# First full version of a pre-norm layer: rotary causal attention, then an eight-expert top-2 feed-forward, in three hand-synchronised blocks

A Trainium2 kernel in raw Bass, reviewed for correctness before it was run.

## The reference

~~~python
import numpy as np
import jax
import jax.numpy as jnp
def _softmax(x, axis=-1):
    return jax.nn.softmax(x, axis=axis)
def _gelu(x):
    return jax.nn.gelu(x, approximate=True)
def _silu(x):
    return jax.nn.silu(x)
def _sigmoid(x):
    return jax.nn.sigmoid(x)
def _layernorm(x, axis=-1, eps=1e-05):
    m = jnp.mean(x, axis=axis, keepdims=True)
    v = jnp.var(x, axis=axis, keepdims=True)
    return (x - m) / jnp.sqrt(v + eps)
def _scatter_add(tgt, idx, src, axis=0):
    return tgt.at[idx].add(src)
def _segment_sum(src, seg, n):
    return jax.ops.segment_sum(src, seg, n)
kernel_name = 'mk_seq_preln_d1_jaxref_r4_a92396'
def setup_inputs(seed: int=0):
    np.random.seed(seed)
    _w = jnp.asarray
    def _L0_attn_setup():
        import jax, jax.numpy as jnp
        import numpy as np
        B, N, D = (4, 512, 256)
        H = 16
        HD = D // H
        SCALE = 1.0 / HD
        NEG = -10000.0
        THETA = 10000.0
        def _rope(t):
            d, n = (t.shape[-1], t.shape[-2])
            inv_freq = 1.0 / THETA ** (jnp.arange(0, d, 2, dtype=jnp.float32) / d)
            ang = jnp.arange(n, dtype=jnp.float32)[:, None] * inv_freq[None, :]
            cos = jnp.repeat(jnp.cos(ang), 2, axis=-1)
            sin = jnp.repeat(jnp.sin(ang), 2, axis=-1)
            x1, x2 = (t[..., ::2], t[..., 1::2])
            rot = jnp.stack([-x2, x1], axis=-1).reshape(t.shape)
            return t * cos + rot * sin
        key = jax.random.key(seed)
        ks = jax.random.split(key, 6)
        s = (1.0 / D) ** 0.5
        return {'x': jax.random.normal(ks[0], (B, N, D), jnp.float32), 'Wq': jax.random.normal(ks[1], (D, D), jnp.float32) * s, 'Wk': jax.random.normal(ks[2], (D, D), jnp.float32) * s, 'Wv': jax.random.normal(ks[3], (D, D), jnp.float32) * s, 'Wo': jax.random.normal(ks[4], (D, D), jnp.float32) * s, 'bo': jnp.zeros((D,), jnp.float32)}
    _L0_attn_in = _L0_attn_setup()
    def _L0_ffn_setup():
        import jax, jax.numpy as jnp
        import numpy as np
        D_MODEL = 256
        D_FF = 1024
        N_EXPERTS = 8
        D_EXPERT = D_FF // N_EXPERTS
        TOP_K = 2
        LB_WEIGHT = 0.01
        B, S = (4, 512)
        def _top_k_softmax(logits, k):
            vals, _ = jax.lax.top_k(logits, k)
            thresh = vals[..., -1:]
            masked = jnp.where(logits >= thresh, logits, -jnp.inf)
            return jax.nn.softmax(masked, axis=-1)
        key = jax.random.key(seed)
        ks = jax.random.split(key, 8)
        x = jax.random.normal(ks[0], (B, S, D_MODEL), dtype=jnp.float32)
        w1 = jax.random.normal(ks[1], (N_EXPERTS, D_MODEL, D_EXPERT), dtype=jnp.float32) * (1.0 / np.sqrt(D_MODEL))
        b1 = jnp.zeros((N_EXPERTS, D_EXPERT), dtype=jnp.float32)
        w2 = jax.random.normal(ks[2], (N_EXPERTS, D_EXPERT, D_MODEL), dtype=jnp.float32) * (1.0 / np.sqrt(D_EXPERT))
        b2 = jnp.zeros((N_EXPERTS, D_MODEL), dtype=jnp.float32)
        centroids = jax.random.normal(ks[3], (N_EXPERTS, D_MODEL), dtype=jnp.float32) * 0.02
        w_route = jax.random.normal(ks[4], (N_EXPERTS, D_MODEL), dtype=jnp.float32) * (1.0 / np.sqrt(D_MODEL))
        return {'x': x, 'w1': w1, 'b1': b1, 'w2': w2, 'b2': b2, 'centroids': centroids, 'w_route': w_route}
    _L0_ffn_in = _L0_ffn_setup()
    _d = {'L0_attn_x': _L0_attn_in['x'], 'L0_attn_Wq': _L0_attn_in['Wq'], 'L0_attn_Wk': _L0_attn_in['Wk'], 'L0_attn_Wv': _L0_attn_in['Wv'], 'L0_attn_Wo': _L0_attn_in['Wo'], 'L0_attn_bo': _L0_attn_in['bo'], 'L0_ffn_w1': _L0_ffn_in['w1'], 'L0_ffn_b1': _L0_ffn_in['b1'], 'L0_ffn_w2': _L0_ffn_in['w2'], 'L0_ffn_b2': _L0_ffn_in['b2'], 'L0_ffn_centroids': _L0_ffn_in['centroids'], 'L0_ffn_w_route': _L0_ffn_in['w_route']}
    _x0 = _d['L0_attn_x']
    _d['L0_attn_x'] = jax.random.normal(jax.random.fold_in(jax.random.key(seed), 1), (4, 2048, 256), dtype=_x0.dtype)
    del _x0
    return _d
def reference(L0_attn_x, L0_attn_Wq, L0_attn_Wk, L0_attn_Wv, L0_attn_Wo, L0_attn_bo, L0_ffn_w1, L0_ffn_b1, L0_ffn_w2, L0_ffn_b2, L0_ffn_centroids, L0_ffn_w_route):
    def _L0_attn_ref(x, Wq, Wk, Wv, Wo, bo):
        import jax, jax.numpy as jnp
        import numpy as np
        B, N, D = (4, 512, 256)
        H = 16
        HD = D // H
        SCALE = 1.0 / HD
        NEG = -10000.0
        THETA = 10000.0
        def _rope(t):
            d, n = (t.shape[-1], t.shape[-2])
            inv_freq = 1.0 / THETA ** (jnp.arange(0, d, 2, dtype=jnp.float32) / d)
            ang = jnp.arange(n, dtype=jnp.float32)[:, None] * inv_freq[None, :]
            cos = jnp.repeat(jnp.cos(ang), 2, axis=-1)
            sin = jnp.repeat(jnp.sin(ang), 2, axis=-1)
            x1, x2 = (t[..., ::2], t[..., 1::2])
            rot = jnp.stack([-x2, x1], axis=-1).reshape(t.shape)
            return t * cos + rot * sin
        b, n, _ = x.shape
        q = (x @ Wq.T).reshape(b, n, H, HD).transpose(0, 2, 1, 3)
        k = (x @ Wk.T).reshape(b, n, H, HD).transpose(0, 2, 1, 3)
        v = (x @ Wv.T).reshape(b, n, H, HD).transpose(0, 2, 1, 3)
        q = _rope(q)
        k = _rope(k)
        i = jnp.arange(n)
        add_mask = jnp.where(i[:, None] >= i[None, :], 0.0, NEG).astype(x.dtype)
        scores = jnp.einsum('bhqd,bhkd->bhqk', q, k) * SCALE + add_mask
        attn = jax.nn.softmax(scores, axis=-1)
        out = jnp.einsum('bhqk,bhkd->bhqd', attn, v)
        out = out.transpose(0, 2, 1, 3).reshape(b, n, H * HD)
        return out @ Wo.T + bo
    def _L0_ffn_ref(x, w1, b1, w2, b2, centroids, w_route):
        import jax, jax.numpy as jnp
        import numpy as np
        D_MODEL = 256
        D_FF = 1024
        N_EXPERTS = 8
        D_EXPERT = D_FF // N_EXPERTS
        TOP_K = 2
        LB_WEIGHT = 0.01
        B, S = (4, 512)
        def _top_k_softmax(logits, k):
            vals, _ = jax.lax.top_k(logits, k)
            thresh = vals[..., -1:]
            masked = jnp.where(logits >= thresh, logits, -jnp.inf)
            return jax.nn.softmax(masked, axis=-1)
        eps = 1e-12
        x_norm = x / jnp.maximum(jnp.linalg.norm(x, axis=-1, keepdims=True), eps)
        c_norm = centroids / jnp.maximum(jnp.linalg.norm(centroids, axis=-1, keepdims=True), eps)
        cos_scores = jnp.einsum('bsd,ed->bse', x_norm, c_norm)
        route_scores = jnp.einsum('bsd,ed->bse', x, w_route)
        logits = cos_scores + route_scores
        gates = _top_k_softmax(logits, TOP_K)
        h = jax.nn.gelu(jnp.einsum('bsd,edh->bseh', x, w1) + b1, approximate=False)
        expert_out = jnp.einsum('bseh,ehd->bsed', h, w2) + b2
        out = jnp.einsum('bse,bsed->bsd', gates, expert_out)
        return out
    x = L0_attn_x
    x = x + _L0_attn_ref(_layernorm(x, axis=-1), L0_attn_Wq, L0_attn_Wk, L0_attn_Wv, L0_attn_Wo, L0_attn_bo)
    x = x + _L0_ffn_ref(_layernorm(x, axis=-1), L0_ffn_w1, L0_ffn_b1, L0_ffn_w2, L0_ffn_b2, L0_ffn_centroids, L0_ffn_w_route)
    return x
_drawn_inputs = setup_inputs
def setup_inputs(seed=0):
    import zlib
    import numpy as np
    out = dict(_drawn_inputs(seed))
    spreads = {'L0_attn_bo': (0.0, 0.1), 'L0_ffn_b1': (0.0, 0.1), 'L0_ffn_b2': (0.0, 0.1)}
    factors = {}
    for name, (base, spread) in spreads.items():
        noise = np.random.default_rng([zlib.crc32(name.encode()), seed]).standard_normal(out[name].shape)
        drawn = base * np.exp(spread * noise) if base else spread * noise
        out[name] = jnp.asarray(drawn.astype(out[name].dtype))
    for name, factor in factors.items():
        out[name] = (out[name] * factor).astype(out[name].dtype)
    return out
~~~

## The kernel

A first version; none has passed the check yet.

The kernel computes the whole layer in three blocks: layernorm with the q/k/v projections and rotary embedding, causal attention, and output projection with the gated experts. Queries and keys are split into three bf16 parts, so that one 96-row matmul gives near-fp32 scores. Columns of ones beside v give the softmax sums in the same matmul that applies the probabilities. Engines run chunk-pipelined with counting semaphores that start at a lead of two chunks, so that the first trips need no special case.

~~~python
from contextlib import ExitStack
import concourse.bass as bass
from concourse import mybir
F32 = mybir.dt.float32
BF16 = mybir.dt.bfloat16
ALU = mybir.AluOpType
ACT = mybir.ActivationFunctionType
AX = mybir.AxisListType
P = 128
B, N, D = 4, 2048, 256
H, HD = 16, 16
E, F = 8, 128
CH = 512
NC = N // CH
NCH = B * NC
TT = CH // P
KD = D // P
JH = 4
NG = H // JH
NKB = N // P
R = 6
QPART = (0, 0, 1, 1, 0, 2)
KPART = (0, 1, 0, 1, 2, 0)
LEAD = 2
def done(n):
    return n + 1 + LEAD
def two_before(n):
    return n - 1 + LEAD
def wait_alone(eng, semaphore, value, passed):
    eng.wait_ge(semaphore, value)
    eng.sem_inc(passed, 1)
def layer_kernel(nc, x, wqk, wv, wo, bo, w1, b1, w2, b2, cent, wr, cos, sin, tri, ident, out):
    ctx = ExitStack()
    with ctx:
        def sb(name, shape, dt=F32):
            return ctx.enter_context(nc.sbuf_tensor(name, shape, dt))
        def sem(name):
            return ctx.enter_context(nc.semaphore(name))
        parts_dram = nc.dram_tensor("parts_dram", (3, 2, NCH, D, CH), BF16, kind="Internal").ap()
        v_dram = nc.dram_tensor("v_dram", (B, P, NG, NKB, JH * 2 * HD), F32, kind="Internal").ap()
        att_dram = nc.dram_tensor("att_dram", (NCH, D, CH), F32, kind="Internal").ap()
        bank = ctx.enter_context(nc.psum_tensor("bank", [P, 8, CH], F32))
        ident_sb = sb("ident_sb", [P, P])
        load_const(nc, ctx, sb, sem, ident, ident_sb)
        with ExitStack() as s1:
            project(nc, s1, x, wqk, wv, cos, sin, ident_sb, bank, parts_dram, v_dram)
        with ExitStack() as s2:
            attend(nc, s2, tri, bank, parts_dram, v_dram, att_dram)
        with ExitStack() as s3:
            experts(nc, s3, x, wo, bo, w1, b1, w2, b2, cent, wr, ident_sb, bank, att_dram, out)
def load_const(nc, ctx, sb, sem, ident, ident_sb):
    loaded = sem("ident_loaded")
    with nc.Block() as block:
        @block.sync
        def _(sp):
            sp.dma_start(ident_sb[:], ident).then_inc(loaded, 16)
            sp.wait_ge(loaded, 16)
def project(nc, ctx, x, wqk, wv, cos, sin, ident_sb, bank, parts_dram, v_dram):
    def sb(name, shape, dt=F32):
        return ctx.enter_context(nc.sbuf_tensor(name, shape, dt))
    def sem(name):
        return ctx.enter_context(nc.semaphore(name))
    NT = 2 * KD
    wqk_sb = sb("wqk_sb", [P, KD, 2 * D])
    wv_sb = sb("wv_sb", [P, KD, D])
    cos_sb = sb("cos_sb", [P, N])
    sin_sb = sb("sin_sb", [P, N])
    x_sb = [sb(f"a_x{u}", [P, TT, D]) for u in range(2)]
    xn = [sb(f"a_xn{u}", [P, TT, D]) for u in range(2)]
    xnT = [sb(f"a_xnT{u}", [P, KD, CH]) for u in range(2)]
    stats = sb("a_stats", [P, TT, 6])
    mv = sb("a_mv", [P, TT, 2])
    std = sb("a_std", [P, TT, 1])
    rstd = sb("a_rstd", [P, TT, 1])
    eps = sb("a_eps", [P, 1])
    cosed = [sb(f"a_cosed{k}", [P, CH]) for k in range(2)]
    swapped = [sb(f"a_swapped{k}", [P, CH]) for k in range(2)]
    rot = [sb(f"a_rot{u}", [P, NT, CH]) for u in range(2)]
    rest = [sb(f"a_rest{u}", [P, NT, CH]) for u in range(2)]
    parts = [sb(f"a_parts{u}", [P, 3, NT, CH], BF16) for u in range(2)]
    v_sb = [sb(f"a_v{u}", [P, TT, H, 2 * HD]) for u in range(2)]
    passed = sem("a_passed")
    weights_loaded = sem("a_weights_loaded")
    x_loaded = [sem(f"a_x_loaded{u}") for u in range(2)]
    parts_stored = [sem(f"a_parts_stored{u}") for u in range(2)]
    v_stored = [sem(f"a_v_stored{u}") for u in range(2)]
    consts_set = sem("a_consts_set")
    ln_step = sem("a_ln_step")
    var_ready = sem("a_var_ready")
    std_ready = sem("a_std_ready")
    xn_ready = sem("a_xn_ready")
    xnT_summed = sem("a_xnT_summed")
    xnT_ready = sem("a_xnT_ready")
    qk_summed = sem("a_qk_summed")
    v_summed = sem("a_v_summed")
    v_ready = sem("a_v_ready")
    rope_step = sem("a_rope_step")
    rot_ready = sem("a_rot_ready")
    part0_ready = sem("a_part0_ready")
    rest_ready = sem("a_rest_ready")
    part1_ready = sem("a_part1_ready")
    part2_ready = sem("a_part2_ready")
    LN_STEPS, ROPE_STEPS = 2, 3 * NT
    def over_chunks(body):
        def run(eng):
            with eng.Fori(0, B - 1) as b:
                for c in range(NC):
                    body(eng, b, c, False)
            for c in range(NC):
                body(eng, B - 1, c, c == NC - 1)
        return run
    def halves(b, c):
        return b * (NC // 2) + c // 2 + 1
    with nc.Block() as block:
        @block.sync
        def _(sp):
            def load_x(n, u):
                sp.dma_start(x_sb[u][:], x[bass.ds(n * CH, CH), :].rearrange("(t p) d -> p t d", p=P))\
                  .then_inc(x_loaded[u], 16)
            load_x(0, 0)
            sp.dma_start(wqk_sb[:], wqk.rearrange("(k p) n -> p k n", p=P)).then_inc(weights_loaded, 16)
            sp.dma_start(wv_sb[:], wv.rearrange("(k p) n -> p k n", p=P)).then_inc(weights_loaded, 16)
            sp.dma_start(cos_sb[:], cos).then_inc(weights_loaded, 16)
            sp.dma_start(sin_sb[:], sin).then_inc(weights_loaded, 16)
            load_x(1, 1)
            def body(sp, b, c, last):
                n, u = b * NC + c, c % 2
                if not (isinstance(n, int) and n + 2 >= NCH):
                    wait_alone(sp, xn_ready, done(n), passed)
                    load_x(n + 2, u)
                wait_alone(sp, v_ready, done(n), passed)
                for t in range(TT):
                    sp.dma_start(v_dram[bass.ds(b, 1), :, :, c * TT + t, :].rearrange("o p g r -> p (o g) r"),
                                 v_sb[u][:, t].rearrange("p (g j) r -> p g (j r)", g=NG)).then_inc(v_stored[u], 16)
                wait_alone(sp, part2_ready, done(n) * NT, passed)
                for i in range(3):
                    for q in range(2):
                        sp.dma_start(parts_dram[i, q, bass.ds(n, 1), :, :].rearrange("o (k p) t -> p (o k) t", p=P),
                                     parts[u][:, i, KD * q:KD * (q + 1)]).then_inc(parts_stored[u], 16)
            over_chunks(body)(sp)
            for u in range(2):
                sp.wait_ge(v_stored[u], 16 * TT * (NCH // 2 + 1))
                sp.wait_ge(parts_stored[u], 16 * 6 * (NCH // 2 + 1))
        @block.tensor
        def _(pe):
            def transposes(n, u):
                pe.wait_ge(xn_ready, done(n))
                pe.wait_ge(xnT_ready, done(n) - 1)
                for k in range(KD):
                    for t in range(TT):
                        mm = pe.transpose(bank[:, k, t * P:(t + 1) * P], xn[u][:, t, k * P:(k + 1) * P], ident_sb[:])
                mm.then_inc(xnT_summed, 1)
            pe.sem_inc(xnT_summed, LEAD)
            pe.wait_ge(weights_loaded, 64)
            transposes(0, 0)
            def body(pe, b, c, last):
                n, u = b * NC + c, c % 2
                pe.wait_ge(xnT_ready, done(n))
                for t in range(NT):
                    pe.wait_ge(rot_ready, n * NT + t + 1)
                    for k in range(KD):
                        mm = pe.matmul(bank[:, 2 + t, :], wqk_sb[:, k, t * P:(t + 1) * P], xnT[u][:, k, :],
                                       start=(k == 0), stop=(k == KD - 1))
                    mm.then_inc(qk_summed, 1)
                if not last:
                    transposes(n + 1, 1 - u)
                pe.wait_ge(v_ready, done(n) - 1)
                for t in range(TT):
                    for k in range(KD):
                        mm = pe.matmul(bank[:, 6 + t // 2, (t % 2) * D:(t % 2 + 1) * D],
                                       xnT[u][:, k, t * P:(t + 1) * P], wv_sb[:, k, :],
                                       start=(k == 0), stop=(k == KD - 1))
                mm.then_inc(v_summed, 1)
            over_chunks(body)(pe)
        @block.scalar
        def _(act):
            act.sem_inc(xnT_ready, LEAD)
            act.sem_inc(v_ready, LEAD)
            def spread(n):
                act.wait_ge(var_ready, n + 1)
                nc.scalar.activation(std[:], mv[:, :, 1:2], ACT.Sqrt, bias=eps[:, 0:1]).then_inc(std_ready, 1)
            def turned(n, u):
                act.wait_ge(xnT_summed, done(n))
                nc.scalar.copy(xnT[u][:], bank[:, 0:KD, :]).then_inc(xnT_ready, 1)
            def part(i, n, u, t):
                if i == 0:
                    act.wait_ge(rot_ready, (n + 1) * NT + t + 1)
                    nc.scalar.copy(parts[u][:, 0, t], rot[u][:, t]).then_inc(part0_ready, 1)
                else:
                    act.wait_ge(rest_ready, n * NT + t + 1)
                    nc.scalar.copy(parts[u][:, 1, t], rest[u][:, t]).then_inc(part1_ready, 1)
            act.wait_ge(consts_set, 3)
            spread(0)
            turned(0, 0)
            def body(act, b, c, last):
                n, u = b * NC + c, c % 2
                if not last:
                    spread(n + 1)
                act.wait_ge(parts_stored[u], 16 * 6 * halves(b, c))
                part(0, n, u, 0)
                part(0, n, u, 1)
                if not last:
                    turned(n + 1, 1 - u)
                part(0, n, u, 2)
                part(1, n, u, 0)
                act.wait_ge(v_summed, n + 1)
                act.wait_ge(v_stored[u], 16 * TT * halves(b, c))
                for a in range(2):
                    ins = nc.scalar.copy(v_sb[u][:, 2 * a:2 * a + 2, :, 0:HD],
                                         bank[:, 6 + a, :].rearrange("p (t h d) -> p t h d", t=2, h=H))
                ins.then_inc(v_ready, 1)
                part(0, n, u, 3)
                for t in range(1, NT):
                    part(1, n, u, t)
            over_chunks(body)(act)
        @block.gpsimd
        def _(pool):
            nc.gpsimd.memset(eps[:], 1e-5).then_inc(consts_set, 1)
            pool.sem_inc(part2_ready, LEAD * NT)
            for u in range(2):
                nc.gpsimd.memset(v_sb[u][:, :, :, HD:2 * HD], 1.0).then_inc(consts_set, 1)
                pool.sem_inc(parts_stored[u], 16 * 6)
                pool.sem_inc(v_stored[u], 16 * TT)
            def rests(n, u, t):
                pool.wait_ge(part0_ready, n * NT + t + 1)
                nc.gpsimd.tensor_tensor(rest[u][:, t], rot[u][:, t], parts[u][:, 0, t], ALU.subtract).then_inc(rest_ready, 1)
            def last_part(n, u, t):
                pool.wait_ge(part1_ready, n * NT + t + 1)
                nc.gpsimd.tensor_tensor(parts[u][:, 2, t], rest[u][:, t], parts[u][:, 1, t], ALU.subtract).then_inc(part2_ready, 1)
            def body(pool, b, c, last):
                n, u = b * NC + c, c % 2
                rests(n, u, 0)
                for t in range(1, NT):
                    rests(n, u, t)
                    last_part(n, u, t - 1)
                last_part(n, u, NT - 1)
            over_chunks(body)(pool)
        @block.vector
        def _(dve):
            dve.sem_inc(xn_ready, LEAD)
            dve.sem_inc(rot_ready, NT)
            def norm(n, loads, u):
                dve.wait_ge(x_loaded[u], 16 * loads)
                for t in range(TT):
                    ins = nc.vector.bn_stats(stats[:, t], x_sb[u][:, t])
                ins.then_inc(ln_step, 1)
                wait_alone(dve, ln_step, n * LN_STEPS + 1, passed)
                for t in range(TT):
                    ins = nc.vector.bn_aggr(mv[:, t], stats[:, t])
                ins.then_inc(var_ready, 1)
                dve.wait_ge(std_ready, n + 1)
                nc.vector.reciprocal(rstd[:], std[:]).then_inc(ln_step, 1)
                dve.wait_ge(ln_step, n * LN_STEPS + 2)
                dve.wait_ge(xnT_summed, two_before(n))
                for t in range(TT):
                    ins = nc.vector.tensor_scalar(xn[u][:, t], x_sb[u][:, t], mv[:, t, 0:1], rstd[:, t],
                                                  ALU.subtract, ALU.mult)
                ins.then_inc(xn_ready, 1)
            def rotate(n, u, c, t):
                a = t % 2
                dve.wait_ge(qk_summed, n * NT + t + 1)
                nc.vector.tensor_tensor(cosed[a][:], bank[:, 2 + t, :], cos_sb[:, c * CH:(c + 1) * CH],
                                        ALU.mult).then_inc(rope_step, 1)
                nc.vector.stream_shuffle(swapped[a][:], bank[:, 2 + t, :],
                                         [i ^ 1 for i in range(32)]).then_inc(rope_step, 1)
                dve.wait_ge(rope_step, n * ROPE_STEPS + 3 * t + 2)
                nc.vector.tensor_tensor(swapped[a][:], swapped[a][:], sin_sb[:, c * CH:(c + 1) * CH],
                                        ALU.mult).then_inc(rope_step, 1)
                dve.wait_ge(rope_step, n * ROPE_STEPS + 3 * t + 3)
                nc.vector.tensor_tensor(rot[u][:, t], cosed[a][:], swapped[a][:], ALU.add).then_inc(rot_ready, 1)
            norm(0, 1, 0)
            def body(dve, b, c, last):
                n, u = b * NC + c, c % 2
                if not last:
                    norm(n + 1, halves(b, c + 1), 1 - u)
                dve.wait_ge(part2_ready, two_before(n) * NT)
                for t in range(NT):
                    rotate(n, u, c, t)
            over_chunks(body)(dve)
def attend(nc, ctx, tri, bank, parts_dram, v_dram, att_dram):
    def sb(name, shape, dt=F32):
        return ctx.enter_context(nc.sbuf_tensor(name, shape, dt))
    def sem(name):
        return ctx.enter_context(nc.semaphore(name))
    q_sb = [sb(f"b_q{u}", [R * HD, JH, N], BF16) for u in range(2)]
    k_sb = [sb(f"b_k{u}", [R * HD, JH, N], BF16) for u in range(2)]
    v_sb = [sb(f"b_v{u}", [P, NKB, JH, 2 * HD]) for u in range(2)]
    tri_sb = sb("b_tri", [P, 2, P])
    PB = 8
    probs = [sb(f"b_probs{i}", [P, 2, CH]) for i in range(PB)]
    o_sb = [sb(f"b_o{i}", [P, CH]) for i in range(2)]
    sums = sb("b_sums", [P, CH])
    o_norm = [sb(f"b_on{i}", [P, CH]) for i in range(2)]
    passed = sem("b_passed")
    tri_loaded = sem("b_tri_loaded")
    qkv_loaded = [sem(f"b_qkv_loaded{u}") for u in range(2)]
    scores_summed = sem("b_scores_summed")
    probs_ready = sem("b_probs_ready")
    probs_masked = sem("b_probs_masked")
    steps_summed = sem("b_steps_summed")
    o_copied = sem("b_o_copied")
    norm_step = sem("b_norm_step")
    o_ready = sem("b_o_ready")
    o_stored = [sem(f"b_o_stored{i}") for i in range(2)]
    LOADS = 2 * R * JH + 1
    steps = [(c, kb) for c in range(NC) for kb in range((c + 1) * TT)]
    GS = len(steps)
    body_steps = [(u, c, kb) for u in range(2) for c, kb in steps]
    SB = len(body_steps)
    on_diagonal = [kb >= c * TT for _, c, kb in body_steps]
    MB = 2 * sum(on_diagonal)
    last_of_chunk = [kb == (c + 1) * TT - 1 for _, c, kb in body_steps]
    def slot(m):
        return bank[:, 2 * (m % 3):2 * (m % 3) + 2, :]
    def first_column(c, kb):
        return max(0, kb - c * TT) * P
    with nc.Block() as block:
        @block.sync
        def _(sp):
            def load(b, g, u):
                for to, picked, q in ((q_sb, QPART, 0), (k_sb, KPART, 1)):
                    for r, part in enumerate(picked):
                        for j in range(JH):
                            row = (g * JH + j) * HD
                            sp.dma_start(to[u][r * HD:(r + 1) * HD, j, :].rearrange("d (c t) -> d c t", c=NC),
                                         parts_dram[part, q, bass.ds(b * NC, NC), row:row + HD, :].rearrange("c d t -> d c t"))\
                              .then_inc(qkv_loaded[u], 16)
                sp.dma_start(v_sb[u][:].rearrange("p k j r -> p (k j r)"),
                             v_dram[bass.ds(b, 1), :, g].rearrange("o p k r -> (o p) (k r)")).then_inc(qkv_loaded[u], 16)
            def stores(b, g):
                for c in range(NC):
                    k = c % 2
                    wait_alone(sp, o_ready, done(b * NG * NC + g * NC + c), passed)
                    for j in range(JH):
                        row = (g * JH + j) * HD
                        sp.dma_start(att_dram[bass.ds(b * NC + c, 1), row:row + HD, :].rearrange("o d t -> (o d) t"),
                                     o_norm[k][j * 2 * HD:j * 2 * HD + HD, :]).then_inc(o_stored[k], 16)
            sp.dma_start(tri_sb[:], tri).then_inc(tri_loaded, 16)
            for u in range(2):
                sp.sem_inc(o_stored[u], 16 * JH)
                load(0, u, u)
            def sequence(b, last):
                for g in range(NG):
                    stores(b, g)
                    if g + 2 < NG or not last:
                        wait_alone(sp, steps_summed, (b * NG + g + 1) * GS, passed)
                        load(b + (g + 2) // NG, (g + 2) % NG, g % 2)
            with sp.Fori(0, B - 1) as b:
                sequence(b, False)
            sequence(B - 1, True)
            for k in range(2):
                sp.wait_ge(o_stored[k], 16 * JH * (B * NG * NC // 2 + 1))
        @block.tensor
        def _(pe):
            with pe.Fori(0, B * NG // 2) as i:
                def scores(m):
                    u, c, kb = body_steps[m // 2]
                    if m % (2 * GS) == 0:
                        pe.wait_ge(qkv_loaded[u], 16 * LOADS * (i + 1))
                    if m >= 3:
                        pe.wait_ge(probs_ready, i * 2 * SB + m - 2)
                    off = first_column(c, kb)
                    for h in range(2):
                        j = 2 * (m % 2) + h
                        mm = pe.matmul(slot(m)[:, h, off:CH], k_sb[u][:, j, kb * P:(kb + 1) * P],
                                       q_sb[u][:, j, c * CH + off:(c + 1) * CH], start=True, stop=True)
                    mm.then_inc(scores_summed, 1)
                def outputs(n):
                    u, c, kb = body_steps[n]
                    if on_diagonal[n]:
                        pe.wait_ge(probs_masked, i * MB + 2 * sum(on_diagonal[:n + 1]))
                    else:
                        pe.wait_ge(probs_ready, i * 2 * SB + 2 * n + 2)
                    if kb == 0:
                        pe.wait_ge(o_copied, two_before(i * 2 * NC + u * NC + c))
                    off = first_column(c, kb)
                    for j in range(JH):
                        mm = pe.matmul(bank[2 * HD * j:2 * HD * (j + 1), 6 + c % 2, off:CH], v_sb[u][:, kb, j, :],
                                       probs[(2 * n + j // 2) % PB][:, j % 2, off:CH],
                                       start=(kb == 0), stop=last_of_chunk[n])
                    mm.then_inc(steps_summed, 1)
                scores(0)
                scores(1)
                scores(2)
                for n in range(SB):
                    if n + 1 < SB:
                        scores(2 * n + 3)
                    if n >= 1:
                        outputs(n - 1)
                    if n + 2 < SB:
                        scores(2 * n + 4)
                outputs(SB - 1)
        @block.scalar
        def _(act):
            with act.Fori(0, B * NG // 2) as i:
                for m in range(2 * SB):
                    u, c, kb = body_steps[m // 2]
                    act.wait_ge(scores_summed, i * 2 * SB + m + 1)
                    if m >= PB:
                        act.wait_ge(steps_summed, i * SB + (m - PB) // 2 + 1)
                    off = first_column(c, kb)
                    nc.scalar.activation(probs[m % PB][:, :, off:CH], slot(m)[:, :, off:CH], ACT.Exp,
                                         scale=1.0 / HD).then_inc(probs_ready, 1)
        @block.gpsimd
        def _(pool):
            pool.wait_ge(tri_loaded, 16)
            with pool.Fori(0, B * NG // 2) as i:
                for m in range(2 * SB):
                    u, c, kb = body_steps[m // 2]
                    if on_diagonal[m // 2]:
                        off = first_column(c, kb)
                        pool.wait_ge(probs_ready, i * 2 * SB + m + 1)
                        nc.gpsimd.tensor_tensor(probs[m % PB][:, :, off:off + P], probs[m % PB][:, :, off:off + P],
                                                tri_sb[:], ALU.mult).then_inc(probs_masked, 1)
        @block.vector
        def _(dve):
            dve.sem_inc(o_copied, LEAD)
            dve.sem_inc(o_ready, LEAD)
            with dve.Fori(0, B * NG // 2) as i:
                for n in range(SB):
                    if not last_of_chunk[n]:
                        continue
                    u, c, _ = body_steps[n]
                    k, q = c % 2, u * NC + c
                    dve.wait_ge(steps_summed, i * SB + n + 1)
                    nc.vector.tensor_copy(o_sb[k][:], bank[:, 6 + k, :]).then_inc(o_copied, 1)
                    wait_alone(dve, o_copied, done(i * 2 * NC + q), passed)
                    nc.vector.stream_shuffle(sums[:], o_sb[k][:], [HD + r % HD for r in range(2 * HD)])\
                      .then_inc(norm_step, 1)
                    dve.wait_ge(norm_step, i * 4 * NC + 2 * q + 1)
                    nc.vector.reciprocal(sums[:], sums[:]).then_inc(norm_step, 1)
                    dve.wait_ge(norm_step, i * 4 * NC + 2 * q + 2)
                    dve.wait_ge(o_stored[k], 16 * JH * (i * NC + q // 2 + 1))
                    nc.vector.tensor_tensor(o_norm[k][:], o_sb[k][:], sums[:], ALU.mult).then_inc(o_ready, 1)
def experts(nc, ctx, x, wo, bo, w1, b1, w2, b2, cent, wr, ident_sb, bank, att_dram, out):
    def sb(name, shape, dt=F32):
        return ctx.enter_context(nc.sbuf_tensor(name, shape, dt))
    def sem(name):
        return ctx.enter_context(nc.semaphore(name))
    wo_sb = sb("c_wo", [P, KD, D])
    bo_sb = sb("c_bo", [P, TT, D])
    w1_sb = sb("c_w1", [P, KD, E, F])
    b1_sb = sb("c_b1", [P, E])
    w2_sb = sb("c_w2", [P, E, D])
    b2_sb = sb("c_b2", [E, D])
    cent_sb = sb("c_cent", [E, D])
    cent_sq = sb("c_cent_sq", [E, D])
    cent_n = sb("c_cent_n", [E, 1])
    cent_s = sb("c_cent_s", [E, 1])
    wr_sb = sb("c_wr", [E, D])
    route = sb("c_route", [P, KD, 2 * E])
    minus_half = sb("c_minus_half", [P, TT])
    half = sb("c_half", [P, TT])
    att_sb = [sb(f"c_att{u}", [P, KD, CH]) for u in range(2)]
    x_sb = [sb(f"c_x{u}", [P, TT, D]) for u in range(2)]
    x2 = [sb(f"c_x2{u}", [P, TT, D]) for u in range(2)]
    xn = [sb(f"c_xn{u}", [P, TT, D]) for u in range(2)]
    xnT = [sb(f"c_xnT{u}", [P, KD, CH]) for u in range(2)]
    stats = sb("c_stats", [P, TT, 6])
    mv = sb("c_mv", [P, TT, 2])
    var_eps = sb("c_var_eps", [P, TT])
    rstd = sb("c_rstd", [P, TT])
    sq = sb("c_sq", [P, TT])
    root = sb("c_root", [P, TT])
    length = [sb(f"c_length{u}", [P, TT]) for u in range(2)]
    scored = sb("c_scored", [P, TT, 2 * E])
    logits = sb("c_logits", [P, TT, E])
    top = sb("c_top", [P, TT, 8])
    shifted = sb("c_shifted", [P, TT, E])
    kept = sb("c_kept", [P, TT, E])
    exps = sb("c_exps", [P, TT, E])
    total = sb("c_total", [P, TT])
    gates = [sb(f"c_gates{u}", [P, TT, E]) for u in range(2)]
    gatesT = sb("c_gatesT", [E, CH])
    hid = [sb(f"c_hid{u}", [P, E, CH]) for u in range(2)]
    acc = [sb(f"c_acc{u}", [P, TT, D]) for u in range(2)]
    y = [sb(f"c_y{u}", [P, TT, D]) for u in range(2)]
    passed = sem("c_passed")
    weights_loaded = sem("c_weights_loaded")
    att_loaded = [sem(f"c_att_loaded{u}") for u in range(2)]
    out_stored = [sem(f"c_out_stored{u}") for u in range(2)]
    consts_set = sem("c_consts_set")
    cent_step = sem("c_cent_step")
    cent_rooted = sem("c_cent_rooted")
    routeT_summed = sem("c_routeT_summed")
    route_ready = sem("c_route_ready")
    o_summed = sem("c_o_summed")
    x2_ready = sem("c_x2_ready")
    ln_step = sem("c_ln_step")
    var_ready = sem("c_var_ready")
    rstd_ready = sem("c_rstd_ready")
    xn_ready = sem("c_xn_ready")
    xnT_summed = sem("c_xnT_summed")
    xnT_ready = sem("c_xnT_ready")
    scores_summed = sem("c_scores_summed")
    gate_step = sem("c_gate_step")
    exps_ready = sem("c_exps_ready")
    gates_ready = sem("c_gates_ready")
    gatesT_summed = sem("c_gatesT_summed")
    gatesT_ready = sem("c_gatesT_ready")
    hid_summed = sem("c_hid_summed")
    hid_ready = sem("c_hid_ready")
    y_summed = sem("c_y_summed")
    y_added = sem("c_y_added")
    YB = (E + 1) * TT // 2
    GATE_STAGES = 10
    WEIGHTS = 8 + TT
    with nc.Block() as block:
        def over_chunks(body):
            def run(eng):
                with eng.Fori(0, NCH // 2 - 1) as i:
                    body(eng, i, 0, False)
                    body(eng, i, 1, False)
                body(eng, NCH // 2 - 1, 0, False)
                body(eng, NCH // 2 - 1, 1, True)
            return run
        @block.sync
        def _(sp):
            def load(n, u):
                sp.dma_start(att_sb[u][:], att_dram[bass.ds(n, 1)].rearrange("o (k p) t -> p (o k) t", p=P))\
                  .then_inc(att_loaded[u], 16)
                sp.dma_start(x_sb[u][:], x[bass.ds(n * CH, CH), :].rearrange("(t p) d -> p t d", p=P))\
                  .then_inc(att_loaded[u], 16)
            weights = [(cent_sb[:], cent), (wr_sb[:], wr), (wo_sb[:], wo.rearrange("(k p) n -> p k n", p=P)),
                       (w1_sb[:, 0], w1[:, 0:P, :].rearrange("e p f -> p e f")),
                       (w1_sb[:, 1], w1[:, P:D, :].rearrange("e p f -> p e f")), (b1_sb[:], b1),
                       (w2_sb[:], w2.rearrange("e f d -> f e d")), (b2_sb[:], b2)]
            weights += [(bo_sb[:, t], bo.partition_broadcast(P)) for t in range(TT)]
            for k, (to, source) in enumerate(weights):
                sp.dma_start(to, source).then_inc(weights_loaded, 16)
            load(0, 0)
            load(1, 1)
            def body(sp, i, u, last):
                n = 2 * i + u
                if not isinstance(i, int):
                    wait_alone(sp, x2_ready, done(n), passed)
                    load(n + 2, u)
                wait_alone(sp, y_added, (done(n)) * YB, passed)
                sp.dma_start(out[bass.ds(n * CH, CH), :].rearrange("(t p) d -> p t d", p=P), y[u][:])\
                  .then_inc(out_stored[u], 16)
            over_chunks(body)(sp)
            for u in range(2):
                sp.wait_ge(out_stored[u], 16 * (NCH // 2 + 1))
        @block.tensor
        def _(pe):
            def projected(n, i, u):
                pe.wait_ge(att_loaded[u], 32 * (i + 1))
                pe.wait_ge(gates_ready, done(n) - 1)
                pe.wait_ge(gatesT_ready, two_before(n))
                for t in range(TT):
                    for k in range(KD):
                        mm = pe.matmul(bank[:, 2 + t // 2, (t % 2) * D:(t % 2 + 1) * D],
                                       att_sb[u][:, k, t * P:(t + 1) * P], wo_sb[:, k, :],
                                       start=(k == 0), stop=(k == KD - 1))
                mm.then_inc(o_summed, 1)
            def turned(n, u):
                pe.wait_ge(xn_ready, done(n))
                pe.wait_ge(xnT_ready, done(n) - 1)
                for k in range(KD):
                    for t in range(TT):
                        mm = pe.transpose(bank[:, 4 + k, t * P:(t + 1) * P], xn[u][:, t, k * P:(k + 1) * P], ident_sb[:])
                mm.then_inc(xnT_summed, 1)
            def routed(n, u):
                pe.wait_ge(xnT_ready, done(n))
                for t in range(TT):
                    for k in range(KD):
                        mm = pe.matmul(bank[:, 2, t * 2 * E:(t + 1) * 2 * E], xnT[u][:, k, t * P:(t + 1) * P],
                                       route[:, k, :], start=(k == 0), stop=(k == KD - 1))
                mm.then_inc(scores_summed, 1)
            pe.sem_inc(xnT_summed, LEAD)
            pe.wait_ge(weights_loaded, 16 * WEIGHTS)
            pe.wait_ge(cent_step, 4)
            for k in range(KD):
                pe.transpose(bank[:, 4, k * 2 * E:k * 2 * E + E], cent_sb[:, k * P:(k + 1) * P], ident_sb[0:E, 0:E])
                mm = pe.transpose(bank[:, 4, k * 2 * E + E:(k + 1) * 2 * E], wr_sb[:, k * P:(k + 1) * P], ident_sb[0:E, 0:E])
            mm.then_inc(routeT_summed, 1)
            pe.wait_ge(route_ready, 1)
            projected(0, 0, 0)
            turned(0, 0)
            routed(0, 0)
            def body(pe, i, u, last):
                n = 2 * i + u
                if not last:
                    projected(n + 1, i + u, 1 - u)
                for e in range(E):
                    pe.wait_ge(hid_ready, n * E + e - 1 + LEAD * E)
                    for k in range(KD):
                        mm = pe.matmul(bank[:, e % 2, :], w1_sb[:, k, e, :], xnT[u][:, k, :],
                                       start=(k == 0), stop=(k == KD - 1))
                    mm.then_inc(hid_summed, 1)
                if not last:
                    turned(n + 1, 1 - u)
                pe.wait_ge(gates_ready, done(n))
                for t in range(TT):
                    mm = pe.transpose(bank[0:E, 3, t * P:(t + 1) * P], gates[u][:, t, :], ident_sb[:])
                mm.then_inc(gatesT_summed, 1)
                for e in range(E):
                    if e == 1 and not last:
                        routed(n + 1, 1 - u)
                    pe.wait_ge(hid_ready, n * E + e + 1 + LEAD * E)
                    for t in range(TT):
                        m = e * TT // 2 + t // 2
                        if t % 2 == 0:
                            pe.wait_ge(y_added, n * YB + m - 2 + LEAD * YB + 1)
                        mm = pe.matmul(bank[:, 6 + m % 2, (t % 2) * D:(t % 2 + 1) * D],
                                       hid[u][:, e, t * P:(t + 1) * P], w2_sb[:, e, :], start=True, stop=True)
                        if t % 2 == 1:
                            mm.then_inc(y_summed, 1)
                pe.wait_ge(gatesT_ready, done(n))
                for t in range(TT):
                    m = E * TT // 2 + t // 2
                    if t % 2 == 0:
                        pe.wait_ge(y_added, n * YB + m - 2 + LEAD * YB + 1)
                    mm = pe.matmul(bank[:, 6 + m % 2, (t % 2) * D:(t % 2 + 1) * D],
                                   gatesT[:, t * P:(t + 1) * P], b2_sb[:], start=True, stop=True)
                    if t % 2 == 1:
                        mm.then_inc(y_summed, 1)
            over_chunks(body)(pe)
        @block.scalar
        def _(act):
            act.sem_inc(xnT_ready, LEAD)
            act.sem_inc(hid_ready, LEAD * E)
            act.sem_inc(gatesT_ready, LEAD)
            def turned(n, u):
                act.wait_ge(xnT_summed, done(n))
                nc.scalar.copy(xnT[u][:], bank[:, 4:4 + KD, :]).then_inc(xnT_ready, 1)
            def exped(n):
                act.wait_ge(gate_step, n * GATE_STAGES + 6)
                nc.scalar.activation(exps[:], shifted[:], ACT.Exp).then_inc(exps_ready, 1)
            act.wait_ge(weights_loaded, 16 * WEIGHTS)
            turned(0, 0)
            exped(0)
            def body(act, i, u, last):
                n = 2 * i + u
                for e in range(E):
                    act.wait_ge(hid_summed, n * E + e + 1)
                    nc.scalar.activation(hid[u][:, e, :], bank[:, e % 2, :], ACT.Gelu, bias=b1_sb[:, e:e + 1])\
                      .then_inc(hid_ready, 1)
                if not last:
                    turned(n + 1, 1 - u)
                act.wait_ge(gatesT_summed, n + 1)
                nc.scalar.copy(gatesT[:], bank[0:E, 3, :]).then_inc(gatesT_ready, 1)
                if not last:
                    exped(n + 1)
            over_chunks(body)(act)
        @block.gpsimd
        def _(pool):
            nc.gpsimd.memset(minus_half[:], -0.5).then_inc(consts_set, 1)
            nc.gpsimd.memset(half[:], 0.5).then_inc(consts_set, 1)
            pool.wait_ge(consts_set, 2)
            pool.wait_ge(cent_step, 2)
            nc.gpsimd.tensor_tensor(cent_s[:], cent_n[:], half[0:E, 0:1], ALU.pow).then_inc(cent_rooted, 1)
            def roots(n):
                pool.wait_ge(var_ready, n + 1)
                nc.gpsimd.tensor_tensor(root[:], sq[:], half[:], ALU.pow).then_inc(rstd_ready, 1)
                nc.gpsimd.tensor_tensor(rstd[:], var_eps[:], minus_half[:], ALU.pow).then_inc(rstd_ready, 1)
            with pool.Fori(0, NCH) as n:
                roots(n)
        @block.vector
        def _(dve):
            dve.sem_inc(x2_ready, LEAD)
            dve.sem_inc(xn_ready, LEAD)
            dve.sem_inc(gates_ready, LEAD)
            dve.sem_inc(y_added, LEAD * YB)
            for u in range(2):
                dve.sem_inc(out_stored[u], 16)
            dve.wait_ge(weights_loaded, 16 * WEIGHTS)
            nc.vector.tensor_tensor(cent_sq[:], cent_sb[:], cent_sb[:], ALU.mult).then_inc(cent_step, 1)
            dve.wait_ge(cent_step, 1)
            nc.vector.tensor_reduce(cent_n[:], cent_sq[:], AX.X, ALU.add).then_inc(cent_step, 1)
            dve.wait_ge(cent_rooted, 1)
            nc.vector.tensor_scalar(cent_s[:], cent_s[:], 1e-12, None, ALU.max).then_inc(cent_rooted, 1)
            dve.wait_ge(cent_rooted, 2)
            nc.vector.reciprocal(cent_n[:], cent_s[:]).then_inc(cent_step, 1)
            dve.wait_ge(cent_step, 3)
            nc.vector.tensor_scalar(cent_sb[:], cent_sb[:], cent_n[:, 0:1], None, ALU.mult).then_inc(cent_step, 1)
            dve.wait_ge(routeT_summed, 1)
            nc.vector.tensor_copy(route[:], bank[:, 4, 0:KD * 2 * E].rearrange("p (k e) -> p k e", k=KD))\
              .then_inc(route_ready, 1)
            def norm(n, i, u):
                dve.wait_ge(att_loaded[u], 32 * (i + 1))
                nc.vector.tensor_tensor(x2[u][:], x_sb[u][:], bo_sb[:], ALU.add).then_inc(ln_step, 1)
                dve.wait_ge(ln_step, n * 3 + 1)
                dve.wait_ge(o_summed, n + 1)
                nc.vector.tensor_tensor(x2[u][:], bank[:, 2:4, :].rearrange("p a (b d) -> p (a b) d", b=2), x2[u][:],
                                        ALU.add).then_inc(x2_ready, 1)
                dve.wait_ge(x2_ready, done(n))
                for t in range(TT):
                    ins = nc.vector.bn_stats(stats[:, t], x2[u][:, t])
                ins.then_inc(ln_step, 1)
                wait_alone(dve, ln_step, n * 3 + 2, passed)
                for t in range(TT):
                    ins = nc.vector.bn_aggr(mv[:, t], stats[:, t])
                ins.then_inc(ln_step, 1)
                dve.wait_ge(ln_step, n * 3 + 3)
                nc.vector.tensor_scalar(sq[:], mv[:, :, 1], float(D), None, ALU.mult)
                nc.vector.tensor_scalar(var_eps[:], mv[:, :, 1], 1e-5, None, ALU.add).then_inc(var_ready, 1)
                dve.wait_ge(rstd_ready, 2 * (n + 1))
                dve.wait_ge(xnT_summed, two_before(n))
                nc.vector.tensor_tensor(length[u][:], root[:], rstd[:], ALU.mult)
                for t in range(TT):
                    ins = nc.vector.tensor_scalar(xn[u][:, t], x2[u][:, t], mv[:, t, 0:1], rstd[:, t:t + 1],
                                                  ALU.subtract, ALU.mult)
                ins.then_inc(xn_ready, 1)
            def gate(n, u, stage):
                def link(ins):
                    ins.then_inc(gate_step, 1)
                if stage == 4:
                    wait_alone(dve, gate_step, n * GATE_STAGES + stage, passed)
                elif stage > 0:
                    dve.wait_ge(gate_step, n * GATE_STAGES + stage)
                if stage == 0:
                    dve.wait_ge(xn_ready, done(n))
                    link(nc.vector.tensor_scalar(length[u][:], length[u][:], 1e-12, None, ALU.max))
                if stage == 1:
                    link(nc.vector.reciprocal(length[u][:], length[u][:]))
                if stage == 2:
                    dve.wait_ge(scores_summed, n + 1)
                    link(nc.vector.tensor_copy(scored[:], bank[:, 2, 0:TT * 2 * E].rearrange("p (t e) -> p t e", t=TT)))
                if stage == 3:
                    for t in range(TT):
                        ins = nc.vector.scalar_tensor_tensor(out=logits[:, t], in0=scored[:, t, 0:E],
                                                             scalar=length[u][:, t:t + 1],
                                                             in1=scored[:, t, E:2 * E], op0=ALU.mult, op1=ALU.add)
                    link(ins)
                if stage == 4:
                    for t in range(TT):
                        ins = nc.vector.max(top[:, t], logits[:, t])
                    link(ins)
                if stage == 5:
                    link(nc.vector.tensor_tensor(shifted[:], logits[:], top[:, :, 0:1].to_broadcast([P, TT, E]),
                                                 ALU.subtract))
                if stage == 6:
                    link(nc.vector.tensor_tensor(kept[:], logits[:], top[:, :, 1:2].to_broadcast([P, TT, E]), ALU.is_ge))
                if stage == 7:
                    dve.wait_ge(exps_ready, n + 1)
                    link(nc.vector.tensor_tensor(kept[:], kept[:], exps[:], ALU.mult))
                if stage == 8:
                    link(nc.vector.tensor_reduce(total[:], kept[:], AX.X, ALU.add))
                if stage == 9:
                    link(nc.vector.reciprocal(total[:], total[:]))
                if stage == 10:
                    nc.vector.tensor_tensor(gates[u][:], kept[:], total[:].unsqueeze(2).to_broadcast([P, TT, E]),
                                            ALU.mult).then_inc(gates_ready, 1)
            def add(n, i, u, m):
                e, a = m // 2, m % 2
                dve.wait_ge(y_summed, n * YB + m + 1)
                if m >= 2:
                    dve.wait_ge(y_added, n * YB + m - 1 + LEAD * YB)
                if e < E:
                    for t in (2 * a, 2 * a + 1):
                        ins = nc.vector.scalar_tensor_tensor(
                            out=acc[u][:, t], in0=bank[:, 6 + m % 2, (t % 2) * D:(t % 2 + 1) * D],
                            scalar=gates[u][:, t, e:e + 1], in1=(x2 if e == 0 else acc)[u][:, t],
                            op0=ALU.mult, op1=ALU.add)
                else:
                    if a == 0:
                        dve.wait_ge(out_stored[u], 16 * (i + 1))
                    ins = nc.vector.tensor_tensor(y[u][:, 2 * a:2 * a + 2],
                                                  bank[:, 6 + m % 2, :].rearrange("p (b d) -> p b d", b=2),
                                                  acc[u][:, 2 * a:2 * a + 2], ALU.add)
                ins.then_inc(y_added, 1)
            norm(0, 0, 0)
            for stage in range(GATE_STAGES + 1):
                gate(0, 0, stage)
            def body(dve, i, u, last):
                n = 2 * i + u
                if not last:
                    norm(n + 1, i + u, 1 - u)
                dve.wait_ge(gates_ready, done(n))
                for m in range(YB):
                    add(n, i, u, m)
                    if not last and 0 <= m - 6 <= GATE_STAGES:
                        gate(n + 1, 1 - u, m - 6)
            over_chunks(body)(dve)
def kernel(**inputs):
    import numpy as np
    import concourse.bacc as bacc
    from concourse.bass_utils import run_bass_kernel_spmd
    def f(name):
        return np.asarray(inputs[name])
    inv_freq = (np.float32(1.0) / np.power(np.float32(10000.0), np.arange(0, HD, 2, dtype=np.float32) / np.float32(HD)))
    angle = np.arange(N, dtype=np.float32)[:, None] * inv_freq.astype(np.float32)[None, :]
    row = np.arange(P) % HD // 2
    cos = np.cos(angle).astype(np.float32).T[row]
    sin = np.sin(angle).astype(np.float32).T[row] * np.where(np.arange(P) % 2 == 0, -1, 1).astype(np.float32)[:, None]
    tri = (np.arange(P)[None, :] >= np.arange(P)[:, None]).astype(np.float32)
    arrays = {
        "x": f("L0_attn_x").reshape(B * N, D),
        "wqk": np.concatenate([f("L0_attn_Wq").T, f("L0_attn_Wk").T], axis=1),
        "wv": f("L0_attn_Wv").T, "wo": f("L0_attn_Wo").T, "bo": f("L0_attn_bo").reshape(1, D),
        "w1": f("L0_ffn_w1"), "b1": f("L0_ffn_b1").T, "w2": f("L0_ffn_w2"), "b2": f("L0_ffn_b2"),
        "cent": f("L0_ffn_centroids"), "wr": f("L0_ffn_w_route"),
        "cos": cos, "sin": sin, "tri": np.stack([tri, tri], axis=1), "ident": np.eye(P, dtype=np.float32),
    }
    arrays = {k: np.ascontiguousarray(a) for k, a in arrays.items()}
    nc = bacc.Bacc("TRN2", target_bir_lowering=False, num_devices=1)
    aps = {k: nc.dram_tensor(k, a.shape, mybir.dt.from_np(a.dtype), kind="ExternalInput").ap() for k, a in arrays.items()}
    out = nc.dram_tensor("out", (B * N, D), F32, kind="ExternalOutput").ap()
    layer_kernel(nc, **aps, out=out)
    r = run_bass_kernel_spmd(nc, [arrays], core_ids=[0])
    return r.results[0]["out"].reshape(B, N, D)
~~~

## The check

The check is the build for the chip, then a run in the instruction-level simulator with its race detector on. The run must end, and the outputs must be finite and agree with the reference within bounds. The ways it can end:

A. it passes
B. a data race: two accesses to the same memory (SBUF, PSUM or DRAM) that nothing orders, a PSUM bank conflict among them
C. a semaphore race: a wait that different increments can meet, or an increment or clear that is not ordered with a wait and can change what the wait sees
D. deadlock or hang: instructions wait on each other for ever, whether the build finds the cycle, the simulator stops, or the run times out
E. NaN or inf turns up in an output or on the way
F. wrong values: finite, but they differ from the reference by more than the check allows
G. a read of memory that was never written or still holds another tile's data, or an access out of bounds
H. the build refuses the kernel: no space, an operand or instruction that the hardware rules do not allow, or a check of the builder such as low-precision accumulation
I. the chip stops the program with an error

## The review, before the run

**Phase 1 counts.** `done(n)` is n+3 and `two_before(n)` is n+1, over a start value of 2. `norm(n)` overwrites `xn[u]` after `xnT_summed >= n+1`, which is the transposes of n-2. PE writes bank 2+t after `rot_ready >= 4n+t+1`. With the start value `NT`, that is tile t of chunk n-1 fully rotated. `rot[u]` is rewritten after `part2_ready >= 4(n+1)`, which is all three parts of n-2. `parts_stored[u]` starts at 96 and grows by 96 per chunk. ACT waits for `96*halves(b, c)`, so only one set of six stores is ever in flight on it. `v_stored` has the same form with 64. Loads reach chunk 15 and stop.

**Phase 1 cycles.** ACT runs `spread(n+1)` first in body n, which is what DVE's `norm(n+1)` needs before it rotates n. PE's `transposes(n+1)` needs only that norm. SP issues x(n+1) before waiting on the parts of n-1. No cycle found.

**Phase 2 score slots.** Slot m%3 is guarded by `probs_ready >= i*160+m-2`. For m<3 in a later trip the guard is absent. The previous trip ended in `outputs(79)`, which waited for the mask of m=158 and 159, so ACT had left all three slots.

**Phase 2 probabilities.** `probs[m%8]` is guarded by `(m - PB) // 2 + 1` steps. Since 160%8 is 0, the first eight of a trip reuse the same slots. Those are covered by PE order: `scores(0)` follows `outputs(79)`. Diagonal steps wait on `probs_masked`, with 64 per trip.

**Phase 2 loads and stores.** A load is 49 DMAs, or 784 counts. The next load into u comes after all steps of that group, so no partial count can satisfy the wait. `o_stored` ends at 64*33 per buffer, as SP expects.

**Phase 2 PSUM accumulation.** Four heads accumulate in one bank at partitions 32j. The Trainium skill's PSUM page says a first matmul clears bits per bank and quadrant, so the four `start=(kb == 0)` matmuls do not disturb each other. kb=0 always has `off` 0, so every column is set before narrower steps add. ACT never reads columns below `off`.

**Phase 3 banks.** Bank 2 holds the projection, then the route scores. `projected(n+1)` waits for gates(n) and gatesT(n-1), so both DVE and ACT have left banks 2 and 3. Banks 6 and 7 alternate on m, and 18 per chunk keeps the parity. `y_added` waits resolve to m-2 on both sides. `routed(n+1)` comes at e==1, well before DVE's stage 2 after m=8. ACT's `exped(n+1)` follows the gatesT copy that PE's b2 matmul needs, so there is no cycle.

**Same-engine hazards.** Every DVE read-after-write found has a wait, among them those on `ln_step`, `rope_step`, `norm_step`, `gate_step` and `y_added`. The Trainium skill's VectorE page requires this. Grouped instructions increment on the last one, which relies on in-order completion.

**Values.** The signed `sin` and the i^1 shuffle match the rotary formula. `root*rstd` is the length of the normalised row. Scores are small enough to exponentiate without a maximum. The six part products drop only terms near fp32 rounding. `tri` keeps q>=k. A near tie in the top-2 choice is the remaining numeric risk.

**Space.** Phase 1 needs about 130 KiB per partition and phase 2 about 122 KiB. PSUM is exactly eight banks. All DRAM scratch is fully written before it is read, and the last stores are awaited.

**Least trust.** The builder's acceptance of some forms: `bo.partition_broadcast(P)` on a (1, D) array, merges such as `"o p g r -> p (o g) r"` that rely on a size-one axis, and fp32 matmuls into partitions 96–127. The Trainium skill's TensorE page lists 96 as a legal tile position. Reuse of freed semaphores between blocks also depends on the builder.

Chances: A 56%, B 7%, C 6%, D 4%, E 2%, F 8%, G 3%, H 13%, I 1%.

Forecast: A

## The result

The version passed the check.

## Why

The run ended with the values in bounds and no report from the race detector. No earlier try and no run with a part left out is shown. What follows is read from the code, and every slip named here is not run.

**Score slots, attention block.** Three slots rotate over 160 score pairs a trip. PE waits `pe.wait_ge(probs_ready, i * 2 * SB + m - 2)`, so the exponential of pair m-3 has left the slot. The first three pairs of a later trip have no such wait. PE reaches them only after `outputs(SB - 1)`, which needs both probability halves of the last step. One count less in that wait would let a matmul write a slot that ScalarE may still be reading.

**Probability tiles.** ScalarE waits `i * SB + (m - PB) // 2 + 1`, which is the step that read pair m-8. The first eight pairs of a later trip rest on PE order: their scores are issued after the previous trip's last outputs.

**Accumulation in one bank.** Four heads accumulate together with `start=(kb == 0)`. By the Trainium skill's PSUM page, a starting matmul clears written-bits over its bank and its 32-partition quadrants. Sixteen columns of v and sixteen of ones give exactly 32 rows per head, so each head owns a quadrant. Heads 16 rows apart would share a quadrant and its bits, so their starts would no longer be independent. The projections put several groups in one bank, but `k` is the inner loop, so each group is complete before the next start.

**Banks 2 and 3, expert block.** The projection of n+1 waits for `gates_ready` at `done(n + 1) - 1`, so the scores of n have been read. It also waits for the gate transpose of n-1 to have been copied. The opposite direction has no wait beside it. The gate transposes of n write bank 3, which held the projection of n+1. They come after `turned(n + 1, 1 - u)`, whose wait on `xn_ready` comes after VectorE read the projection. `routed` is held off bank 2 by `xnT_ready` in the same way. With the transposes placed before `turned`, nothing would order them behind that read.

**DMA counts.** A group load is 2·6·4 + 1 = 49 transfers, or 784. Each buffer has its own semaphore, and the next load into it waits for `steps_summed` of the whole group. One semaphore shared by both buffers could reach 784 through a mixture of two loads.

**Leads.** `done(n)` is n+3 and `two_before(n)` is n+1 over a start of 2. The latter therefore means that n-2 is finished. `rot_ready` starts at 4, so PE waits for tile t of the previous chunk to be rotated before it overwrites the bank.

**Numerics.** Three bf16 parts and six products drop only the products of parts 1·2, 2·1 and 2·2. Scores have a spread of about 0.25 after division by 16, so the exponential needs no maximum.

The pass does not show which waits are strictly needed, nor how close the values came to the bounds. It also does not show whether semaphores are reused between the blocks.

## On a chip

No chip run is shown. The Trainium skill's ScalarE page gives shipped Exp and Sqrt tables that are not fp32-exact, so a near tie for the second expert could resolve differently from the reference; the code keeps every logit that is at least `top[:, :, 1:2]`. Speed is not shown at all.

## The review in hindsight

The forecast was right. What supports it is turning waits into counts and following them over the trip boundary, as with the unguarded score slots: "The previous trip ended in `outputs(79)`".

One ordering was left open. For banks 2 and 3 the review closes only the projection's write, "so both DVE and ACT have left banks 2 and 3". It does not ask what keeps the gate transposes off bank 3 while VectorE reads the next chunk's projection. The answer is the code order, `turned(n + 1, 1 - u)` before the transposes, and it holds.

The space paragraph gives no figure for the third block, which comes to roughly 117 KiB per partition and fits. The remark that 160 is a multiple of 8 carries no weight, because PE order alone covers the first eight pairs.

The largest doubt, 13% on the build refusing the kernel over forms such as the size-one merges and the broadcast, could not be closed from the code; the build took them.

## What to carry to other kernels

In a hand-synchronised loop, look for the waits that are skipped on the first items of a trip, and find which earlier wait covers them, on the same engine or on an engine it waits for. For a PSUM bank with two uses, check the handover both ways, since one way may rest only on the order of code. When several accumulation groups share a bank, check that each owns its quadrants or finishes before the next starts. Where loads into two buffers can be in flight together and a wait is for one of them, count DMA semaphores per buffer, with one full set in flight at each wait, so that a mixture of two loads cannot reach the count.
